# Pre-summed adjacency counts on the vector engine for the mask and count units, with the count units and bias matmul moved later in the layer-0 schedule

A Trainium2 kernel in raw Bass, reviewed for correctness before it was run.

## The reference

~~~python
import numpy as np
import jax
import jax.numpy as jnp
def _softmax(x, axis=-1):
    return jax.nn.softmax(x, axis=axis)
def _gelu(x):
    return jax.nn.gelu(x, approximate=True)
def _silu(x):
    return jax.nn.silu(x)
def _sigmoid(x):
    return jax.nn.sigmoid(x)
def _layernorm(x, axis=-1, eps=1e-05):
    m = jnp.mean(x, axis=axis, keepdims=True)
    v = jnp.var(x, axis=axis, keepdims=True)
    return (x - m) / jnp.sqrt(v + eps)
def _scatter_add(tgt, idx, src, axis=0):
    return tgt.at[idx].add(src)
def _segment_sum(src, seg, n):
    return jax.ops.segment_sum(src, seg, n)
kernel_name = 'mk_gnn_preln_d2_gnn_r32_8db48f'
def setup_inputs(seed: int=0):
    np.random.seed(seed)
    _w = jnp.asarray
    def _rec_inputs():
        import jax
        import jax.numpy as jnp
        _gk = jax.random.key(seed)
        x = -6.415e-05 + 1 * jax.random.normal(jax.random.fold_in(_gk, 1), (625, 512), jnp.float32)
        src = jax.random.randint(jax.random.fold_in(_gk, 2), (10000,), 0, 625, jnp.int32)
        dst = jax.random.randint(jax.random.fold_in(_gk, 3), (10000,), 0, 625, jnp.int32)
        _o = jnp.argsort(dst, stable=True)
        src = src[_o]
        dst = dst[_o]
        edge_type_3 = jax.random.randint(jax.random.fold_in(_gk, 13), (10000,), 0, 3, jnp.int32)
        node_type_3 = jax.random.randint(jax.random.fold_in(_gk, 14), (625,), 0, 3, jnp.int32)
        return (x, src, dst, edge_type_3, node_type_3)
    x, src, dst, edge_type_3, node_type_3 = _rec_inputs()
    def _L0_gnn_setup():
        import jax, jax.numpy as jnp
        import numpy as np
        N_NODES = 625
        N_EDGES = 150000
        D_IN = 512
        D_OUT = 512
        N_REL = 3
        N_NT = 3
        key = jax.random.key(seed)
        ks = jax.random.split(key, 8)
        x = jax.random.normal(ks[0], (N_NODES, D_IN), dtype=jnp.float32)
        W_rel = jax.random.normal(ks[1], (N_REL, D_IN, D_OUT), dtype=jnp.float32) * 0.02
        b_rel = jnp.zeros((N_REL, D_OUT), dtype=jnp.float32)
        W_self = jax.random.normal(ks[2], (N_NT, D_IN, D_OUT), dtype=jnp.float32) * 0.02
        b_self = jnp.zeros((N_NT, D_OUT), dtype=jnp.float32)
        edge_src = jax.random.randint(ks[3], (N_EDGES,), 0, N_NODES, dtype=jnp.int32)
        edge_dst = jax.random.randint(ks[4], (N_EDGES,), 0, N_NODES, dtype=jnp.int32)
        edge_type = jax.random.randint(ks[5], (N_EDGES,), 0, N_REL, dtype=jnp.int32)
        node_type = jax.random.randint(ks[6], (N_NODES,), 0, N_NT, dtype=jnp.int32)
        return {'x': x, 'W_rel': W_rel, 'b_rel': b_rel, 'W_self': W_self, 'b_self': b_self, 'edge_src': edge_src, 'edge_dst': edge_dst, 'edge_type': edge_type, 'node_type': node_type}
    _L0_gnn_all = _L0_gnn_setup()
    _L0_gnn_in = {k: v for k, v in _L0_gnn_all.items() if k in ('W_rel', 'b_rel', 'W_self', 'b_self')}
    del _L0_gnn_all
    def _L1_gnn_setup():
        import jax, jax.numpy as jnp
        import numpy as np
        from math import sqrt
        N = 50000
        E = 25000
        D_EMB = 512
        DK = 64
        DV = 64
        HEADS = 8
        def _attention_message(Q, K, V, senders, receivers, n_nodes):
            scale = 1.0 / sqrt(Q.shape[-1])
            scores = jnp.einsum('ehd,ehd->eh', Q[receivers], K[senders]) * scale
            smax = jax.ops.segment_max(scores, receivers, num_segments=n_nodes)
            ex = jnp.exp(scores - smax[receivers])
            denom = jax.ops.segment_sum(ex, receivers, num_segments=n_nodes)
            att = ex / denom[receivers]
            out = jax.ops.segment_sum(att[:, :, None] * V[senders], receivers, num_segments=n_nodes)
            return (out, att)
        key = jax.random.key(seed)
        k1, k2, k3, k4 = jax.random.split(key, 4)
        x = jax.random.normal(k1, (N, D_EMB), dtype=jnp.float32)
        edge_index = jax.random.randint(k2, (2, E), 0, N, dtype=jnp.int64)
        out_qkv = (2 * DK + DV) * HEADS
        W_qkv = jax.random.normal(k3, (out_qkv, D_EMB), dtype=jnp.float32) / sqrt(D_EMB)
        b_qkv = jnp.zeros((out_qkv,), dtype=jnp.float32)
        W_ff = jax.random.normal(k4, (D_EMB, DV * HEADS), dtype=jnp.float32) / sqrt(DV * HEADS)
        b_ff = jnp.zeros((D_EMB,), dtype=jnp.float32)
        return {'x': x, 'edge_index': edge_index, 'W_qkv': W_qkv, 'b_qkv': b_qkv, 'W_ff': W_ff, 'b_ff': b_ff}
    _L1_gnn_all = _L1_gnn_setup()
    _L1_gnn_in = {k: v for k, v in _L1_gnn_all.items() if k in ('W_qkv', 'b_qkv', 'W_ff', 'b_ff')}
    del _L1_gnn_all
    return {'x': x, 'src': src, 'dst': dst, 'edge_type_3': edge_type_3, 'node_type_3': node_type_3, 'L0_gnn_W_rel': _L0_gnn_in['W_rel'], 'L0_gnn_b_rel': _L0_gnn_in['b_rel'], 'L0_gnn_W_self': _L0_gnn_in['W_self'], 'L0_gnn_b_self': _L0_gnn_in['b_self'], 'L1_gnn_W_qkv': _L1_gnn_in['W_qkv'], 'L1_gnn_b_qkv': _L1_gnn_in['b_qkv'], 'L1_gnn_W_ff': _L1_gnn_in['W_ff'], 'L1_gnn_b_ff': _L1_gnn_in['b_ff']}
def reference(x, src, dst, edge_type_3, node_type_3, L0_gnn_W_rel, L0_gnn_b_rel, L0_gnn_W_self, L0_gnn_b_self, L1_gnn_W_qkv, L1_gnn_b_qkv, L1_gnn_W_ff, L1_gnn_b_ff):
    import jax
    import jax.numpy as jnp
    def _L0_gnn_ref(x, W_rel, b_rel, W_self, b_self, edge_src, edge_dst, edge_type, node_type):
        import jax, jax.numpy as jnp
        import numpy as np
        N_NODES = 625
        N_EDGES = 150000
        D_IN = 512
        D_OUT = 512
        N_REL = 3
        N_NT = 3
        xr = jnp.einsum('nd,rde->rne', x, W_rel)
        msg = xr[edge_type, edge_src] + b_rel[edge_type]
        agg = jax.ops.segment_sum(msg, edge_dst, num_segments=N_NODES)
        xs = jnp.einsum('nd,tde->tne', x, W_self)
        h_self = xs[node_type, jnp.arange(N_NODES)] + b_self[node_type]
        return jax.nn.relu(h_self + agg)
    def _L1_gnn_ref(x, edge_index, W_qkv, b_qkv, W_ff, b_ff):
        import jax, jax.numpy as jnp
        import numpy as np
        from math import sqrt
        N = 50000
        E = 25000
        D_EMB = 512
        DK = 64
        DV = 64
        HEADS = 8
        def _attention_message(Q, K, V, senders, receivers, n_nodes):
            scale = 1.0 / sqrt(Q.shape[-1])
            scores = jnp.einsum('ehd,ehd->eh', Q[receivers], K[senders]) * scale
            smax = jax.ops.segment_max(scores, receivers, num_segments=n_nodes)
            ex = jnp.exp(scores - smax[receivers])
            denom = jax.ops.segment_sum(ex, receivers, num_segments=n_nodes)
            att = ex / denom[receivers]
            out = jax.ops.segment_sum(att[:, :, None] * V[senders], receivers, num_segments=n_nodes)
            return (out, att)
        n_nodes = x.shape[0]
        qkv = x @ W_qkv.T + b_qkv
        Q, K, V = jnp.split(qkv, [DK * HEADS, 2 * DK * HEADS], axis=-1)
        Q = Q.reshape(n_nodes, HEADS, DK)
        K = K.reshape(n_nodes, HEADS, DK)
        V = V.reshape(n_nodes, HEADS, DV)
        senders, receivers = (edge_index[0], edge_index[1])
        msg, _ = _attention_message(Q, K, V, senders, receivers, n_nodes)
        out = msg.reshape(n_nodes, HEADS * DV) @ W_ff.T + b_ff
        return out
    edge_index = jnp.stack([src, dst])
    h = jnp.maximum(_layernorm(x, axis=-1), 0.0)
    x = x + _L0_gnn_ref(h, L0_gnn_W_rel, L0_gnn_b_rel, L0_gnn_W_self, L0_gnn_b_self, src, dst, edge_type_3, node_type_3)
    h = jnp.maximum(_layernorm(x, axis=-1), 0.0)
    x = x + _L1_gnn_ref(h, edge_index, L1_gnn_W_qkv, L1_gnn_b_qkv, L1_gnn_W_ff, L1_gnn_b_ff)
    return x
_drawn_inputs = setup_inputs
def setup_inputs(seed=0):
    import zlib
    import numpy as np
    out = dict(_drawn_inputs(seed))
    spreads = {'L0_gnn_b_rel': (0.0, 0.1),
     'L0_gnn_b_self': (0.0, 0.1),
     'L1_gnn_b_qkv': (0.0, 0.1),
     'L1_gnn_b_ff': (0.0, 0.1)}
    factors = {}
    for name, (base, spread) in spreads.items():
        noise = np.random.default_rng([zlib.crc32(name.encode()), seed]).standard_normal(out[name].shape)
        drawn = base * np.exp(spread * noise) if base else spread * noise
        out[name] = jnp.asarray(drawn.astype(out[name].dtype))
    for name, factor in factors.items():
        out[name] = (out[name] * factor).astype(out[name].dtype)
    return out
~~~

## The kernel before

This version passed the check below.

Parts that the change does not touch are left out, as marked.

~~~python
from contextlib import ExitStack
import concourse.bass as bass
from concourse import mybir
F32 = mybir.dt.float32
F32R = mybir.dt.float32r
F16 = mybir.dt.float16
F8 = mybir.dt.float8e4
U32 = mybir.dt.uint32
I32 = mybir.dt.int32
ALU = mybir.AluOpType
ACT = mybir.ActivationFunctionType
AX = mybir.AxisListType
P = 128
BIG = 1.0e30
EPS = 1e-5
EXACT16 = 2048
def gnn_kernel(nc, x_d, src_d, dst_d, etype_d, ntype_d, wrel_d, brel_d, wself_d, bself_d,
               wqkv_d, bqkv_d, wff_d, bff_d, out_d):
    N, D = x_d.shape
    E = src_d.shape[0]
    R = wrel_d.shape[0]
    T = wself_d.shape[0]
    DK = 64
    H = D // DK
    KD = D // P
    NT = -(-N // P)
    NP = NT * P
    LAST = N - (NT - 1) * P
    EVEN = LAST // 16 * 16
    EL = 125
    EC = E // EL
    WIN = 32
    NW = NP // WIN
    G, F = 6, 1
    PIPE_FROM, PIPE_OVER = 8, 11
    HALF = NP // 2
    NK = N + N % 2
    KEY_COLS = (HALF, NK - HALF)
    SORTED = NT + T - 1
    SP = SORTED * P
    KEYS = NT * R * WIN
    SCALE = float(DK) ** -0.5
    BG = 32
    BROWS = 2 * BG + R + T
    NS, NPR = 3, 6
    assert (N, D, E, R, T) == (625, 512, 10000, 3, 3) and EC * EL == E
    with ExitStack() as ctx:
        def sb(name, shape, dt):
            return ctx.enter_context(nc.sbuf_tensor(name, shape, dt))
        def sem(name):
            return ctx.enter_context(nc.semaphore(name))
# ... lines 52 to 89 left out
        Z_BYTES = 2 * KD * NP * 4
        W_BYTES = 2 * KD * D * 4
        RAW_BYTES = KD * D * 4
        ctx.enter_context(nc.sbuf_tensor("arena", [P, 167936 // 4], F32))
# ... lines 94 to 104 left out
        zT = [place("zT_even", o_z0, [P, 2, KD, NP], F32R), place("zT_odd", o_z1, [P, 2, KD, NP], F32R)]
        h2T = place("h2T", o_z1, [P, 2, KD, NP], F32R)
        w_hl = [place(f"w_hl{i}", o_w + i * W_BYTES, [P, 2, KD, D], F32R) for i in range(2)]
        raw = [place(f"raw{i}", o_raw + i * RAW_BYTES, [P, KD, D], F32) for i in range(2)]
        h16 = place("h16", o_r4, [P, 2, NT, D], F16)
        adjT = place("adjT", o_r4 + 10240, [P, NT, R, NP], F16)
        adjT_res = place("adjT_res", o_r4 + 29440, [P, NT, R, NP], F8)
        key_hot = place("key_hot", o_r4 + 39040, [P, 2, G, KEYS], F16)
        row_hot = place("row_hot", o_r4 + 50560, [P, 2, G, P], F16)
        further_key = place("further_key", o_r4 + 53632, [P, F, KEYS], F16)
        further_row = place("further_row", o_r4 + 54592, [P, F, P], F16)
        iota = place("iota", o_r4 + 54848, [P, KEYS], F16)
        picked = place("picked", o_r4 + 55808, [P, 2, NW * G], F32)
        picked_row = place("picked_row", o_r4 + 61504, [P, NW * G], F16)
        pick = place("pick", o_r4 + 56768, [EC, NW, G], F32)
        pick_iota = place("pick_iota", o_r4 + 57248, [EC, NW, G], F32)
        tiles_i = place("tiles_i", o_r4 + 57728, [EC, 2, EL], I32)
        mcount = place("mcount", o_r4 + 39040, [P, 2, 512], F32)
        edges_f = place("edges_f", o_r4 + 58752, [EC, 3, EL], F32)
        below = place("below", o_r4 + 60256, [P, P], F32)
        ones = place("ones", o_r4 + 60768, [P, P], F32)
        bounds = place("bounds", o_r4 + 64000, [1, 3, 32], I32)
        bounds_f = place("bounds_f", o_r4 + 64384, [1, 4, 32], F32)
        tile_iota = place("tile_iota", o_r4 + 61280, [P, 8], F32)
        full = place("full", o_r4 + 61312, [P, NT], F32)
        above = place("above", o_r4 + 61344, [P, T, NT], F32)
        place_f = place("place_f", o_r4 + 61408, [P, NT, T], F32)
        place_n = place("place_n", o_r4 + 61472, [P, NT], F32)
        zero_rows = place("zero_rows", o_ss, [P, D], F32)
        mlog = place("mlog", o_r4 + 43136, [P, 2, 512], F32)
        self_sum = place("self_sum", o_ss, [P, NT, D], F32)
        in0 = place("in0", o_z0, [P, NT, D], F32)
        wqkvT = place("wqkvT", o_r4, [P, 2, KD, 3 * D], F32R)
        wffT = place("wffT", o_r4 + 49152, [P, 2, KD, D], F32R)
        q_st = place("q_st", o_z0, [P, H, NP], F32R)
        k_hi = place("k_hi", o_z0 + 20480, [P, H, NP], F32R)
        k_lo = place("k_lo", o_z0 + 40960, [P, H, NP], F32R)
        v_sb = place("v_sb", o_z0 + 61440, [P, NT, D], F32)
# ... lines 143 to 149 left out
        sorted_d = nc.dram_tensor("sorted_rows", [SP, D], F32, kind="Internal").ap()
        self_d = nc.dram_tensor("self_rows", [SP, D], F32, kind="Internal").ap()
        norm_hl = place("norm_hl", o_r4 + 35328, [P, 2, H, DK], F32R)
        banks = ctx.enter_context(nc.psum_tensor("banks", [P, 8, 512], F32))
# ... lines 154 to 185 left out
        s_self = sem("s_self")
        s_var = sem("s_var")
        s_factor = sem("s_factor")
        s_std = sem("s_std")
        s_y0 = sem("s_y0")
        s_y = sem("s_y")
        s_h16hi = sem("s_h16hi")
        s_whi = sem("s_whi")
        s_wlo = sem("s_wlo")
        s_unit = sem("s_unit")
        s_uhi = sem("s_uhi")
        s_ufree = sem("s_ufree")
        s_gemm = sem("s_gemm")
        s_acc = sem("s_acc")
        s_mc = sem("s_mc")
        s_ln = sem("s_ln")
        s_h16lo = sem("s_h16lo")
        s_mask = sem("s_mask")
        s_qk = sem("s_qk")
        s_qhi = sem("s_qhi")
        s_kcp = sem("s_kcp")
        s_kcl = sem("s_kcl")
        s_kcd = sem("s_kcd")
        s_sc = sem("s_sc")
        s_smax = sem("s_smax")
        s_exp = sem("s_exp")
        s_tr = sem("s_tr")
        s_pta = sem("s_pta")
        s_ptd = sem("s_ptd")
        s_pv = sem("s_pv")
        s_norm = sem("s_norm")
        s_rb = sem("s_rb")
        s_rsb = sem("s_rsb")
        s_msg = sem("s_msg")
        s_mhi = sem("s_mhi")
        s_mlo = sem("s_mlo")
        s_ff = sem("s_ff")
        s_xb = sem("s_xb")
        s_fin = sem("s_fin")
        s_out = [sem("s_out0"), sem("s_out1")]
        def z_units(r):
            return [("z", r, dt, half) for dt in range(KD) for half in range(2)]
        schedule = [("cnt", 0, 0), ("cnt", 1, 0)] + z_units(0) + z_units(1)
        for it in range(NT):
            schedule += [("gemm", 0, it), ("m", it, 0), ("m", it, 1)]
        schedule += z_units(2)
        wt_units = [("wt", g, kt) for g in range(3) for kt in range(KD)]
        for it in range(NT):
            schedule += [("gemm", 1, it)] + wt_units[3 * it:3 * it + 3]
        schedule += [("wt", 3, 0), ("wt", 3, 1)]
        for it in range(NT):
            schedule += [("gemm", 2, it), ("sum", it)]
            if it >= 2:
                schedule.append(("h2T", it - 2, 0))
            schedule.append(("ln", it))
            if it == 0:
                schedule += [("wt", 3, 2), ("wt", 3, 3)]
        schedule += [("v", 0, 0), ("v", 1, 0), ("h2T", 3, 0), ("v", 2, 0), ("h2T", 4, 0), ("v", 3, 0), ("v", 4, 0)]
        schedule += [("k", a, half) for a in range(KD) for half in range(2)]
        schedule += [("q", a, half) for a in range(KD) for half in range(2)]
        ring = [u for u in schedule if u[0] not in ("gemm", "sum", "ln")]
        number = {u: n for n, u in enumerate(ring)}
        def bank(u):
            return banks[:, 5 + number[u] % 3, :]
# ... lines 250 to 259 left out
        m_units = [u for u in ring if u[0] == "m"]
        def m_cols(part):
            return (0, 4 * P) if part == 0 else (4 * P, P)
        TURN, PV, RB, FF, FF_STEP = 3.2, 2.8, 10.8, 2.2, 0.3
# ... lines 264 to 271 left out
        for it in range(NT):
            msg_at = max(pv_at[(it + 1) * KD - 1], it * H + RB) + 0.1
            placed += [((it + 1) * H, "norm", it), (it * H + RB, "rb", it)]
            if it < NT - 1:
                placed += [(msg_at, "msg", it * KD + a) for a in range(KD)]
                placed += [(msg_at + FF + FF_STEP * kt, "ff", it * KD + kt) for kt in range(KD)]
                placed.append((msg_at + FF + FF_STEP * (KD - 1) + 0.1, "out", it))
            else:
                pair_at = [max(pv_at[it * KD + a // 2 * 2 + 1], it * H + RB) + 0.1 for a in range(KD)]
                placed += [(pair_at[a], "msg", it * KD + a) for a in range(KD)]
                placed += [(pair_at[-1] + FF_STEP * kt, "ff", it * KD + kt) for kt in range(KD)]
                placed.append((pair_at[-1] + FF_STEP * KD, "out", it))
        attention = [(kind, n) for _, kind, n in sorted(placed, key=lambda step: step[0])]
        KCOPY = [(a, hh) for a in range(KD) for hh in range(2)]
        KCOPY_DVE = [(a, 1) for a in range(KD - 2, KD)]
        KCOPY_POOL = [c for c in KCOPY if c not in KCOPY_DVE]
        def pv_place(it, a):
            return banks[:, 4, a * P:(a + 1) * P] if it < NT - 1 else banks[:, a, 0:P]
        def split_count(n):
            return 4 * min(n, KD) + 2 * max(n - KD, 0)
        WINDOW_CHUNKS, PICK, PICKED, BOUNDS, EDGE_KEYS, MASKS, BIASES = 3, 6, 7, 10, 11, 14, 16
        BIASES_IN = 9 * 16
        FILLS = 25
        b_raw = ybuf[0:BROWS, 0, :]
        block = ctx.enter_context(nc.Block())
        @block.sync
        def _(sp):
            sp.dma_start(edges_i[:, 1, :], dst_d.rearrange("(c p) -> c p", p=EL)).then_inc(s_dst, 16)
            sp.dma_start(edges_i[:, 0, :], src_d.rearrange("(c p) -> c p", p=EL)).then_inc(s_edges, 16)
            sp.wait_ge(s_fill, 2)
            sp.dma_start(xs[:, 0:NT - 1, :], x_d[0:(NT - 1) * P, :].rearrange("(t p) d -> p t d", p=P)
                         ).then_inc(s_x, 16)
            sp.dma_start(xs[0:EVEN, NT - 1, :], x_d[(NT - 1) * P:(NT - 1) * P + EVEN, :]).then_inc(s_x, 16)
            sp.dma_start(xs[EVEN:LAST, NT - 1, :], x_d[(NT - 1) * P + EVEN:N, :]).then_inc(s_x, 16)
            sp.wait_ge(s_x, 48)
            def self_weights(t):
                sp.dma_start(w_self[:, t * KD * D:(t + 1) * KD * D].rearrange("p (k n) -> p k n", k=KD),
                             wself_d[t].rearrange("(k p) n -> p k n", p=P)).then_inc(s_wself[t], 16)
            self_weights(0)
# ... lines 311 to 316 left out
            for q in range(R + 4):
# ... lines 318 to 323 left out
                elif q >= 2:
                    sp.wait_ge(s_unit, number[("wt", q - 2 - R, KD - 1)] + 1)
                if q < R:
                    w = wrel_d[q].rearrange("(k p) n -> p k n", p=P)
# ... lines 328 to 332 left out
            for it in range(NT):
                rows = P if it < NT - 1 else EVEN
                sp.wait_ge(s_fin, it + 1)
                sp.dma_start(out_d[it * P:it * P + rows, :], ybuf[0:rows, it % 2, :]).then_inc(s_out[it % 2], 16)
            it = NT - 1
            sp.dma_start(out_d[it * P + EVEN:N, :], ybuf[EVEN:LAST, it % 2, :]).then_inc(s_out[it % 2], 16)
# ... lines 339 to 341 left out
        def _(pool):
# ... lines 343 to 360 left out
            pool.wait_ge(s_fill, 4)
            nc.gpsimd.tensor_copy(ident16[:], ident[:]).then_inc(s_fill, 1)
            nc.gpsimd.tensor_copy(ident_r[:], ident[:]).then_inc(s_ident, 1)
            nc.gpsimd.memset(zero_rows[:], 0.0).then_inc(s_fill, 1)
# ... lines 365 to 372 left out
            nc.gpsimd.affine_select(out=below[:], in_=ones[:], compare_op=ALU.is_gt, fill=0.0, base=0,
                                    pattern=[[1, P]], channel_multiplier=-1).then_inc(s_fill, 1)
            nc.gpsimd.memset(sel6[:], 0.0).then_inc(s_fill, 1)
            nc.gpsimd.memset(mask6[:], 0.0).then_inc(s_fill, 1)
            nc.gpsimd.memset(eps_c[:], EPS).then_inc(s_fill, 1)
            pool.wait_ge(s_fill, 20)
            for r in range(R):
                nc.gpsimd.memset(sel6[:, r, r:BROWS:BG], 1.0).then_inc(s_fill, 1)
            def weights_lo(q, kt):
                pool.wait_ge(s_whi, q + 1)
                nc.gpsimd.tensor_tensor(w_hl[q % 2][:, 1, kt], raw[q % 2][:, kt],
                                        w_hl[q % 2][:, 0, kt].bitcast(F32), ALU.subtract).then_inc(s_wlo, 1)
            pool.wait_ge(s_place, 1)
            pool.wait_ge(s_zero, 16)
# ... lines 387 to 403 left out
            for n, u in enumerate(m_units):
                _, it, part = u
                c0, cn = m_cols(part)
                pool.wait_ge(s_ln, n + 1)
                pool.wait_ge(s_ufree, number[u] + 1)
                nc.gpsimd.tensor_tensor(mask_add[:, it, c0:c0 + cn], mask_add[:, it, c0:c0 + cn],
                                        mlog[:, n % 2, 0:cn], ALU.subtract).then_inc(s_mask, 1)
            for kt in range(KD):
                weights_lo(2, kt)
            for it in range(NT):
                pool.wait_ge(s_bias, BIASES_IN)
                pool.wait_ge(s_y, it + 1)
                nc.gpsimd.tensor_tensor(xs[:, it, :], xs[:, it, :], bff_rows[:], ALU.add).then_inc(s_xb, 1)
            pool.wait_ge(s_xb, NT)
            for n, (a, hh) in enumerate(KCOPY_POOL):
# ... lines 419 to 422 left out
                nc.gpsimd.tensor_copy(k_lo[other:other + 64, 2 * a + hh, 0:NK],
                                      k_lo[me:me + 64, 2 * a + hh, 0:NK].bitcast(F32)).then_inc(s_kcl, 1)
            pool.wait_ge(s_kcl, len(KCOPY_POOL))
            for n in range(NT * KD):
                it, a = divmod(n, KD)
# ... lines 428 to 431 left out
        def _(act):
            act.dma_start(edges_i[:, 2, :], etype_d.rearrange("(c p) -> c p", p=EL)).then_inc(s_edges, 16)
            act.wait_ge(s_fill, 1)
            act.dma_start(ntype_i[0:NT - 1, :], ntype_d[0:(NT - 1) * P].rearrange("(t p) -> t p", p=P)
# ... lines 436 to 443 left out
            def weights_hi(q):
                act.wait_ge(s_raw[q % 2], 16 * (q // 2 + 1))
                if q < 2:
                    act.wait_ge(s_pipe, len(pipe))
                else:
                    act.wait_ge(s_gemm, q - 1)
                nc.scalar.activation(w_hl[q % 2][:, 0], raw[q % 2][:], ACT.Copy).then_inc(s_whi, 1)
            def standard_deviation(layer, t0, t1, count):
                act.wait_ge(s_var, count)
                nc.scalar.activation(rstd[:, layer, t0:t1, 0], mv[:, layer, t0:t1, 1], ACT.Sqrt,
                                     bias=eps_c[:]).then_inc(s_std, 1)
            def store_window(w):
                act.wait_ge(s_slot, G * (w + 1))
                nc.scalar.activation(adjT[:, :, :, w * WIN:(w + 1) * WIN],
                                     banks[:, w % 2, 0:NT * R * WIN].rearrange("p (t r i) -> p t r i", t=NT, r=R),
                                     ACT.Copy).then_inc(s_adj, 1)
            act.wait_ge(s_fill, FILLS)
            nc.scalar.activation(warm[:, 0:1], eps_c[:], ACT.Sqrt)
# ... lines 462 to 477 left out
            def unit_part(u):
                kind = u[0]
                if kind not in ("z", "wt", "h2T", "q", "k"):
                    return
                act.wait_ge(s_unit, number[u] + 1)
                if kind == "h2T":
                    it = u[1]
# ... lines 485 to 494 left out
                elif kind == "wt":
                    _, g, kt = u
                    if u == ("wt", 0, 0):
                        act.wait_ge(s_mask, len(m_units))
                    to = wqkvT[:, 0, kt, g * D:(g + 1) * D] if g < 3 else wffT[:, 0, kt, :]
                    ins = nc.scalar.activation(to, bank(u), ACT.Copy)
# ... lines 501 to 523 left out
            for w in range(NW):
# ... lines 525 to 528 left out
                if w == 4:
                    act.wait_ge(s_bias, BIASES_IN)
                    nc.scalar.activation(bhl[:], b_raw, ACT.Copy).then_inc(s_bhi, 1)
                if 9 <= w < 9 + NT:
                    h16_hi(w - 9)
            weights_hi(0)
            n_ln = 0
            for u in schedule:
# ... lines 537 to 547 left out
                if u[0] == "ln":
# ... lines 549 to 551 left out
                    if it >= 2:
                        act.wait_ge(s_unit, number[("h2T", it - 2, 0)] + 1)
                    nc.scalar.activation(ybuf[:, it % 2, :], xs[:, it, :], ACT.Identity, bias=shift[:, 1, it:it + 1],
                                         scale=rstd[:, 1, it, 1:2]).then_inc(s_y, 1)
# ... lines 556 to 606 left out
        def _(dve):
# ... lines 608 to 642 left out
            nc.vector.scalar_tensor_tensor(out=edges_f[:, 0, :], in0=tiles_i[:, 0, :], scalar=-float(P),
                                           in1=edges_i[:, 0, :], op0=ALU.mult, op1=ALU.add).then_inc(s_keys, 1)
            nc.vector.tensor_scalar(edges_f[:, 1, :], edges_f[:, 1, :], 1.0, None, ALU.add).then_inc(s_keys, 1)
            dve.wait_ge(s_prep, 2)
            nc.vector.tensor_tensor(pick[:], pick_iota[:],
# ... lines 648 to 717 left out
            def hot_group(w):
                par = w % 2
                if w >= 2:
                    dve.wait_ge(s_slot, G * (w - 1))
                nc.vector.tensor_tensor(row_hot[:, par], iota[:, 0:P].unsqueeze(1).broadcast_to([P, G, P]),
                                        picked_row[:, w * G:(w + 1) * G].unsqueeze(2).broadcast_to([P, G, P]),
# ... lines 724 to 727 left out
            def all_groups():
                with dve.If(widest > G):
                    dve.wait_ge(s_adj, NW)
                    for w in range(NW):
                        lo = dve.value_load(bounds[0:1, 0, w:w + 1], min_val=0, max_val=EC)
# ... lines 733 to 741 left out
                        counts = banks[:, w % 2, 0:KEYS].rearrange("p (t r i) -> p t r i", t=NT, r=R)
                        nc.vector.tensor_copy(adjT[:, :, :, w * WIN:(w + 1) * WIN], counts).then_inc(s_copied, 1)
                        dve.wait_ge(s_copied, w + 1)
                        nc.vector.tensor_tensor(
                            adjT_res[:, :, :, w * WIN:(w + 1) * WIN], counts, adjT[:, :, :, w * WIN:(w + 1) * WIN],
                            ALU.subtract, saturate=False).then_inc(s_stored, 1)
                nc.vector.engine_nop().then_inc(s_whole, 1)
            def unit_part(u):
                kind = u[0]
                b = bank(u)
                dve.wait_ge(s_unit, number[u] + 1)
                if u in act_done:
                    dve.wait_ge(s_uhi, act_done[u])
                if kind == "h2T":
                    it = u[1]
                    nc.vector.scalar_tensor_tensor(
                        out=h2T[:, 1, :, it * P:(it + 1) * P], in0=b.rearrange("p (k i) -> p k i", k=KD), scalar=0.0,
                        in1=h2T[:, 0, :, it * P:(it + 1) * P].bitcast(F32), op0=ALU.max, op1=ALU.subtract
                    ).then_inc(s_ufree, 1)
                elif kind == "cnt":
                    half = u[1]
# ... lines 763 to 765 left out
                    nc.vector.tensor_tensor(cnt6[lo_rows, cols], b[lo_rows, 0:HALF],
                                            cnt6[lo_rows, cols].bitcast(F32), ALU.subtract).then_inc(s_ufree, 1)
                elif kind == "z":
                    _, r, dt, half = u
                    cols = slice(half * HALF, (half + 1) * HALF)
                    nc.vector.tensor_tensor(zT[r % 2][:, 1, dt, cols], b[:, 0:HALF],
                                            zT[r % 2][:, 0, dt, cols].bitcast(F32), ALU.subtract
                                            ).then_inc(s_ufree, 1)
                elif kind == "wt":
                    _, g, kt = u
                    to = (lambda part: wqkvT[:, part, kt, g * D:(g + 1) * D]) if g < 3 else \
                         (lambda part: wffT[:, part, kt, :])
                    nc.vector.tensor_tensor(to(1), b, to(0).bitcast(F32), ALU.subtract).then_inc(s_ufree, 1)
                elif kind == "m":
                    _, it, part = u
# ... lines 781 to 786 left out
                    nc.vector.tensor_scalar(mask_add[:, it, c0:c0 + cn], b[:, 0:cn], 0.0, BIG,
                                            ALU.is_equal, ALU.mult).then_inc(s_ufree, 1)
                elif kind == "v":
                    jt = u[1]
                    dve.wait_ge(s_bias, BIASES_IN)
                    nc.vector.tensor_tensor(v_sb[:, jt, :], b, bv_rows[:], ALU.add).then_inc(s_ufree, 1)
                elif kind == "q":
                    nc.vector.engine_nop().then_inc(s_ufree, 1)
                    if u[2] == 1 and u[1] < KD - 1:
                        split_q(u[1])
                else:
                    nc.vector.engine_nop().then_inc(s_ufree, 1)
                    if u[2] == 1:
                        split_k(u[1])
# ... lines 801 to 847 left out
            for w in range(NW):
                if w == 3:
                    dve.wait_ge(s_keys, EDGE_KEYS)
                    widest = dve.value_load(bounds[0:1, 2, NW:NW + 1], min_val=1, max_val=EC)
                if w < NW - 2:
                    hot_group(w + 2)
                if w == 4:
                    masks()
                if w == 8:
                    biases()
                if w == 10:
                    dve.wait_ge(s_bhi, 1)
                    nc.vector.tensor_tensor(bhl[BG:BG + R + T, :], b_raw[BG:BG + R + T, :],
                                            bhl[BG:BG + R + T, :].bitcast(F32), ALU.subtract).then_inc(s_blo, 1)
            all_groups()
            for u in schedule:
                if u[0] == "sum":
                    it = u[1]
                    dve.wait_ge(s_self, 16 * NT)
                    dve.wait_ge(s_acc, it + 1)
                    chain(nc.vector.tensor_tensor(self_sum[:, it, :], banks[:, it, :], self_sum[:, it, :],
                                                  ALU.add))
                    chain(nc.vector.scalar_tensor_tensor(out=xs[:, it, :], in0=self_sum[:, it, :], scalar=0.0,
                                                         in1=xs[:, it, :], op0=ALU.max, op1=ALU.add))
                    statistics(1, it).then_inc(s_var, 1)
                elif u[0] == "ln":
                    it = u[1]
                    dve.wait_ge(s_std, 2 + it)
                    factors(1, it, it + 1)
                elif u[0] != "gemm":
                    unit_part(u)
            for step in attention:
                kind, n = step
                if kind == "smax":
                    it, h = divmod(n, H)
# ... lines 883 to 931 left out
        def _(pe):
            mm = nc.tensor.matmul
            PASSES = ((0, 0), (0, 1), (1, 0))
# ... lines 935 to 941 left out
            mm(banks[0:EC, 3, 64:64 + NW], win_c[:, 2:3].broadcast_to([NW, EC]), ident[0:NW, 0:NW], start=True,
               stop=True, skip_group_check=True).then_inc(s_prep, 1)
            pe.wait_ge(s_keys, PICK)
            for k in range(2):
# ... lines 946 to 961 left out
            def first_chunks(w):
                if w >= 2:
                    pe.wait_ge(s_adj, w - 1)
                for k in range(G):
                    pe.wait_ge(s_hot, w * G + k + 1)
                    mm(banks[:, w % 2, 0:KEYS], row_hot[:, w % 2, k, :], key_hot[:, w % 2, k, :],
                       start=(k == 0), stop=True, skip_group_check=True).then_inc(s_slot, 1)
            first_chunks(0)
            pe.wait_ge(s_type, 1 + T)
# ... lines 971 to 978 left out
            def all_chunks():
                with pe.If(widest > G):
                    pe.wait_ge(s_adj, NW)
                    for w in range(NW):
                        count = pe.value_load(bounds[0:1, 2, w:w + 1], min_val=1, max_val=EC)
# ... lines 984 to 987 left out
                        with pe.Fori(0, count, F):
                            pe.wait_ge(s_further, pe.snap(filled, min_val=1, max_val=1 << 20))
                            pe.reg_add(filled, filled, F)
                            for k in range(F):
                                mm(banks[:, w % 2, 0:KEYS], further_row[:, k, :], further_key[:, k, :],
                                   start=False, stop=True, skip_group_check=True).then_inc(s_taken, 1)
                        mm(banks[:, w % 2, 500:501], ident16[:], ident16[:, 0:1], start=False, stop=True,
                           skip_group_check=True).then_inc(s_again, 1)
            def pipe_unit(u):
                kind, t = u
                n = pipe_no[u]
                if n >= 3:
                    pe.wait_ge(s_pcopy, n - 2)
                if kind == "turn":
                    pe.wait_ge(s_hs[0 if t < 2 else 1], 16)
                    for kt in range(KD):
                        ins = nc.tensor.transpose(pipe_bank(u)[:, kt * P:(kt + 1) * P], hs[:, t, kt * P:(kt + 1) * P],
                                                  ident[:])
                else:
                    pe.wait_ge(s_wself[min(t, T - 1)], 16)
                    pe.wait_ge(s_pcopy, pipe_no[("turn", t)] + 1)
                    for kt in range(KD):
                        ins = mm(pipe_bank(u), hsT[:, t % 4, kt, :], w_self[:, bass.ds(offsets[t] + kt * D, D)],
                                 start=(kt == 0), stop=(kt == KD - 1))
                ins.then_inc(s_pipe, 1)
            def take_bank(u):
                if number[u] == 0:
                    pe.wait_ge(s_keys, BIASES)
                if number[u] >= 3:
                    pe.wait_ge(s_ufree, number[u] - 2)
            def unit(u):
                kind = u[0]
                take_bank(u)
                b = bank(u)
                if kind == "h2T":
                    it = u[1]
                    pe.wait_ge(s_y, it + 1)
                    rows = ybuf[:, it % 2, :]
                    for kt in range(KD):
                        ins = nc.tensor.transpose(b[:, kt * P:(kt + 1) * P], rows[:, kt * P:(kt + 1) * P], ident[:])
                elif kind == "cnt":
                    half = u[1]
                    cols = slice(half * HALF, (half + 1) * HALF)
                    if half == 0:
                        pe.wait_ge(s_adj, NW)
                        pe.wait_ge(s_whole, 1)
                        pe.wait_ge(s_keys, MASKS)
                        pe.wait_ge(s_fill, FILLS)
                    for it in range(NT):
                        a, z = max(it * P, half * HALF), min((it + 1) * P, (half + 1) * HALF)
                        if a < z:
                            mm(b[0:BROWS, a - half * HALF:z - half * HALF], mask6[:, it, :],
                               ident16[:, a - it * P:z - it * P], start=(a == half * HALF), stop=False,
                               skip_group_check=True)
                    with pe.If(widest > EXACT16 // EL):
                        for r in range(R):
                            for jt in range(NT):
                                mm(b[0:BROWS, 0:HALF], sel6[:, r, :], adjT_res[:, jt, r, cols], start=False,
                                   stop=False, skip_group_check=True)
                    for r in range(R):
                        for jt in range(NT):
                            ins = mm(b[0:BROWS, 0:HALF], sel6[:, r, :], adjT[:, jt, r, cols], start=False,
                                     stop=(r == R - 1 and jt == NT - 1), skip_group_check=True)
                elif kind == "z":
                    _, r, dt, half = u
                    cols = slice(half * HALF, (half + 1) * HALF)
                    if (r, dt, half) == (0, 0, 0):
                        pe.wait_ge(s_h16lo, NT)
                    feats = slice(dt * P, (dt + 1) * P)
                    pairs = [(p, jt) for jt in range(NT) for p in range(2)]
                    def add(adj, pick, start, stop):
                        for n, (p, jt) in enumerate(pick):
                            ins = mm(b[:, 0:HALF], h16[:, p, jt, feats], adj[:, jt, r, cols],
                                     start=(start and n == 0), stop=(stop and n == len(pick) - 1),
                                     skip_group_check=True)
                        return ins
                    add(adjT, pairs[:-1], True, False)
                    with pe.If(widest > EXACT16 // EL):
                        add(adjT_res, pairs, False, False)
                    ins = add(adjT, pairs[-1:], False, True)
                elif kind == "m":
                    _, it, part = u
                    tiles = range(4) if part == 0 else range(4, NT)
                    items = [(r, jt) for jt in tiles for r in range(R)]
                    def add(adj, pick, start, stop):
                        for n, (r, jt) in enumerate(pick):
                            rows = (jt - tiles[0]) * P
                            ins = mm(b[:, rows:rows + P], adj[:, jt, r, it * P:(it + 1) * P], ident16[:],
                                     start=(start and n == 0), stop=(stop and n == len(pick) - 1),
                                     skip_group_check=True)
                        return ins
                    add(adjT, items[:-1], True, False)
                    with pe.If(widest > EXACT16 // EL):
                        add(adjT_res, items, False, False)
                    ins = add(adjT, items[-1:], False, True)
                elif kind == "wt":
                    _, g, kt = u
                    q = R + g
                    pe.wait_ge(s_raw[q % 2], 16 * (q // 2 + 1))
                    for o in range(4):
                        ins = nc.tensor.transpose(b[:, o * P:(o + 1) * P], raw[q % 2][:, o, kt * P:(kt + 1) * P],
                                                  ident[:])
                elif kind in ("q", "k"):
                    _, a, half = u
                    o = (0 if kind == "q" else D) + a * P
                    cn = KEY_COLS[half] if kind == "k" else HALF
                    if u == ("k", 0, 0):
                        pe.wait_ge(s_ufree, number[("h2T", NT - 1, 0)] + 1)
                    n = 0
                    for kt in range(KD):
# ... lines 1098 to 1102 left out
                else:
                    pe.wait_ge(s_ufree, number[("h2T", u[1], 0)] + 1)
                    ins = gemm(b, h2T, u[1], wqkvT, 2 * D, D)
                ins.then_inc(s_unit, 1)
            def gemm(to, lhs, it, weights, c0, cn, start=True):
                n = 0
                for kt in range(KD):
# ... lines 1110 to 1126 left out
                if w == 6:
                    pe.wait_ge(s_bias, BIASES_IN)
                    nc.tensor.transpose(banks[:, 5, 0:3 * KD], bqkv_r[:], ident[0:3 * KD, 0:3 * KD]
                                        ).then_inc(s_prep, 1)
            all_chunks()
            for u in schedule:
                if u[0] in ("sum", "ln"):
                    continue
                if u[0] != "gemm":
                    unit(u)
                    continue
                _, r, it = u
                if it == 0:
                    pe.wait_ge(s_wlo, KD * (r + 1))
                    pe.wait_ge(s_ufree, number[("z", r, KD - 1, 1)] + 1)
                if r == 0:
                    if it == 0:
                        pe.wait_ge(s_blo, 1)
                    mm(banks[:, it, :], cnt6[:, it * P:(it + 1) * P], bhl[:], start=True, stop=False,
                       skip_group_check=True)
                ins = gemm(banks[:, it, :], zT[r % 2], it, w_hl[r % 2], 0, D, start=False)
                if r == R - 1:
                    ins.then_inc(s_acc, 1)
                elif it == NT - 1:
                    ins.then_inc(s_gemm, 1)
            for step in attention:
                kind, n = step
                if kind == "score":
                    it, h = divmod(n, H)
                    if n < H and n % 2 == 0:
                        pe.wait_ge(s_qk, split_count(KD + n // 2 + 1))
                        pe.wait_ge(s_qhi, 2 * (n // 2 + 1))
                    if n == 0:
                        pe.wait_ge(s_kcp, 2 * KD)
                        pe.wait_ge(s_kcl, len(KCOPY_POOL))
                        pe.wait_ge(s_kcd, len(KCOPY_DVE))
                    if n >= 2:
                        pe.wait_ge(s_smax, n - 1)
# ... lines 1165 to 1170 left out
                elif kind == "turn":
                    pe.wait_ge(s_exp, (4 * n + 3) // NT + 1)
                    if n == 0:
                        pe.wait_ge(s_ufree, len(ring))
                    if n >= 2:
                        pe.wait_ge(s_pta if n % 2 == 0 else s_ptd, n // 2)
                    for i in range(4):
                        h, jt = divmod(4 * n + i, NT)
# ... lines 1179 to 1226 left out
INPUTS = ["x", "src", "dst", "edge_type_3", "node_type_3", "L0_gnn_W_rel", "L0_gnn_b_rel", "L0_gnn_W_self",
          "L0_gnn_b_self", "L1_gnn_W_qkv", "L1_gnn_b_qkv", "L1_gnn_W_ff", "L1_gnn_b_ff"]
def kernel(**inputs):
# ... lines 1230 to 1234 left out
    for name in INPUTS:
        a = np.ascontiguousarray(inputs[name])
        arrays[f"in_{name}_dram"] = a
        args.append(nc.dram_tensor(f"in_{name}_dram", a.shape, mybir.dt.from_np(a.dtype), kind="ExternalInput").ap())
    shape = inputs["x"].shape
    args.append(nc.dram_tensor("out_0_dram", shape, F32, kind="ExternalOutput").ap())
# ... lines 1241 to 1244 left out
~~~

## The change

The mask units and the count units ran one matmul for every (relation, source tile) pair of the adjacency counts. The change lets the vector engine, beside the first two rounds of z units, add the counts over relations into `rel_sum` and over source tiles into `src_sum`, in space that the one-hot buffers no longer need. PE then runs one matmul per source tile for a mask and three for a count, and the many-edges case keeps the full form under `If`/`Else`. The count units move behind the masks, so the bias matmul joins the accumulation at relation 1 instead of opening it.

~~~diff
--- before.py
+++ after.py
@@ -119,8 +119,10 @@
         pick = place("pick", o_r4 + 56768, [EC, NW, G], F32)
         pick_iota = place("pick_iota", o_r4 + 57248, [EC, NW, G], F32)
         tiles_i = place("tiles_i", o_r4 + 57728, [EC, 2, EL], I32)
         mcount = place("mcount", o_r4 + 39040, [P, 2, 512], F32)
+        rel_sum = place("rel_sum", o_r4 + 47360, [P, NT, NP], F16)
+        src_sum = place("src_sum", o_r4 + 53760, [P, R, NP], F16)
         edges_f = place("edges_f", o_r4 + 58752, [EC, 3, EL], F32)
         below = place("below", o_r4 + 60256, [P, P], F32)
         ones = place("ones", o_r4 + 60768, [P, P], F32)
         bounds = place("bounds", o_r4 + 64000, [1, 3, 32], I32)
@@ -197,8 +199,10 @@
         s_ufree = sem("s_ufree")
         s_gemm = sem("s_gemm")
         s_acc = sem("s_acc")
         s_mc = sem("s_mc")
+        s_rsum = sem("s_rsum")
+        s_ssum = sem("s_ssum")
         s_ln = sem("s_ln")
         s_h16lo = sem("s_h16lo")
         s_mask = sem("s_mask")
         s_qk = sem("s_qk")
@@ -224,12 +228,12 @@
         s_fin = sem("s_fin")
         s_out = [sem("s_out0"), sem("s_out1")]
         def z_units(r):
             return [("z", r, dt, half) for dt in range(KD) for half in range(2)]
-        schedule = [("cnt", 0, 0), ("cnt", 1, 0)] + z_units(0) + z_units(1)
+        schedule = z_units(0) + z_units(1)
         for it in range(NT):
             schedule += [("gemm", 0, it), ("m", it, 0), ("m", it, 1)]
-        schedule += z_units(2)
+        schedule += [("cnt", 0, 0), ("cnt", 1, 0)] + z_units(2)
         wt_units = [("wt", g, kt) for g in range(3) for kt in range(KD)]
         for it in range(NT):
             schedule += [("gemm", 1, it)] + wt_units[3 * it:3 * it + 3]
         schedule += [("wt", 3, 0), ("wt", 3, 1)]
@@ -291,8 +295,9 @@
             return 4 * min(n, KD) + 2 * max(n - KD, 0)
         WINDOW_CHUNKS, PICK, PICKED, BOUNDS, EDGE_KEYS, MASKS, BIASES = 3, 6, 7, 10, 11, 14, 16
         BIASES_IN = 9 * 16
         FILLS = 25
+        RSUMS, SSUMS = NT * (R - 1), R * (NT - 1)
         b_raw = ybuf[0:BROWS, 0, :]
         block = ctx.enter_context(nc.Block())
         @block.sync
         def _(sp):
@@ -859,9 +864,35 @@
                     dve.wait_ge(s_bhi, 1)
                     nc.vector.tensor_tensor(bhl[BG:BG + R + T, :], b_raw[BG:BG + R + T, :],
                                             bhl[BG:BG + R + T, :].bitcast(F32), ALU.subtract).then_inc(s_blo, 1)
             all_groups()
+            def relation_sum(n):
+                jt, step = divmod(n, R - 1)
+                if step:
+                    dve.wait_ge(s_rsum, n)
+                nc.vector.tensor_tensor(rel_sum[:, jt, :], adjT[:, jt, 0, :] if step == 0 else rel_sum[:, jt, :],
+                                        adjT[:, jt, step + 1, :], ALU.add).then_inc(s_rsum, 1)
+            def source_sum(n):
+                r, step = divmod(n, NT - 1)
+                if step:
+                    dve.wait_ge(s_ssum, n)
+                nc.vector.tensor_tensor(src_sum[:, r, :], adjT[:, 0, r, :] if step == 0 else src_sum[:, r, :],
+                                        adjT[:, step + 1, r, :], ALU.add).then_inc(s_ssum, 1)
+            def sums_beside(u):
+                n = z_units(0).index(u) if u[1] == 0 else KD * 2 + z_units(1).index(u)
+                if n == 0:
+                    dve.wait_ge(s_slot, G * NW)
+                if n < RSUMS // 2:
+                    relation_sum(2 * n)
+                    relation_sum(2 * n + 1)
+                elif n - RSUMS // 2 < SSUMS:
+                    source_sum(n - RSUMS // 2)
+                if n == 4 * KD - 1:
+                    for m in range(n - RSUMS // 2 + 1, SSUMS):
+                        source_sum(m)
             for u in schedule:
+                if u[0] == "z" and u[1] < 2:
+                    sums_beside(u)
                 if u[0] == "sum":
                     it = u[1]
                     dve.wait_ge(s_self, 16 * NT)
                     dve.wait_ge(s_acc, it + 1)
@@ -1011,8 +1042,10 @@
                                  start=(kt == 0), stop=(kt == KD - 1))
                 ins.then_inc(s_pipe, 1)
             def take_bank(u):
                 if number[u] == 0:
+                    pe.wait_ge(s_adj, NW)
+                    pe.wait_ge(s_whole, 1)
                     pe.wait_ge(s_keys, BIASES)
                 if number[u] >= 3:
                     pe.wait_ge(s_ufree, number[u] - 2)
             def unit(u):
@@ -1028,10 +1061,9 @@
                 elif kind == "cnt":
                     half = u[1]
                     cols = slice(half * HALF, (half + 1) * HALF)
                     if half == 0:
-                        pe.wait_ge(s_adj, NW)
-                        pe.wait_ge(s_whole, 1)
+                        pe.wait_ge(s_ssum, SSUMS)
                         pe.wait_ge(s_keys, MASKS)
                         pe.wait_ge(s_fill, FILLS)
                     for it in range(NT):
                         a, z = max(it * P, half * HALF), min((it + 1) * P, (half + 1) * HALF)
@@ -1041,14 +1073,19 @@
                                skip_group_check=True)
                     with pe.If(widest > EXACT16 // EL):
                         for r in range(R):
                             for jt in range(NT):
-                                mm(b[0:BROWS, 0:HALF], sel6[:, r, :], adjT_res[:, jt, r, cols], start=False,
-                                   stop=False, skip_group_check=True)
-                    for r in range(R):
-                        for jt in range(NT):
-                            ins = mm(b[0:BROWS, 0:HALF], sel6[:, r, :], adjT[:, jt, r, cols], start=False,
-                                     stop=(r == R - 1 and jt == NT - 1), skip_group_check=True)
+                                for part in (adjT_res, adjT):
+                                    ins = mm(b[0:BROWS, 0:HALF], sel6[:, r, :], part[:, jt, r, cols], start=False,
+                                             stop=(part is adjT and r == R - 1 and jt == NT - 1),
+                                             skip_group_check=True)
+                        ins.then_inc(s_unit, 1)
+                    with pe.Else():
+                        for r in range(R):
+                            ins = mm(b[0:BROWS, 0:HALF], sel6[:, r, :], src_sum[:, r, cols], start=False,
+                                     stop=(r == R - 1), skip_group_check=True)
+                        ins.then_inc(s_unit, 1)
+                    return
                 elif kind == "z":
                     _, r, dt, half = u
                     cols = slice(half * HALF, (half + 1) * HALF)
                     if (r, dt, half) == (0, 0, 0):
@@ -1068,19 +1105,25 @@
                 elif kind == "m":
                     _, it, part = u
                     tiles = range(4) if part == 0 else range(4, NT)
                     items = [(r, jt) for jt in tiles for r in range(R)]
-                    def add(adj, pick, start, stop):
-                        for n, (r, jt) in enumerate(pick):
+                    if u == m_units[0]:
+                        pe.wait_ge(s_rsum, RSUMS)
+                    with pe.If(widest > EXACT16 // EL):
+                        for adj in (adjT, adjT_res):
+                            for n, (r, jt) in enumerate(items):
+                                rows = (jt - tiles[0]) * P
+                                ins = mm(b[:, rows:rows + P], adj[:, jt, r, it * P:(it + 1) * P], ident16[:],
+                                         start=(adj is adjT and n == 0),
+                                         stop=(adj is adjT_res and n == len(items) - 1), skip_group_check=True)
+                        ins.then_inc(s_unit, 1)
+                    with pe.Else():
+                        for jt in tiles:
                             rows = (jt - tiles[0]) * P
-                            ins = mm(b[:, rows:rows + P], adj[:, jt, r, it * P:(it + 1) * P], ident16[:],
-                                     start=(start and n == 0), stop=(stop and n == len(pick) - 1),
-                                     skip_group_check=True)
-                        return ins
-                    add(adjT, items[:-1], True, False)
-                    with pe.If(widest > EXACT16 // EL):
-                        add(adjT_res, items, False, False)
-                    ins = add(adjT, items[-1:], False, True)
+                            ins = mm(b[:, rows:rows + P], rel_sum[:, jt, it * P:(it + 1) * P], ident16[:],
+                                     start=(jt == tiles[0]), stop=(jt == tiles[-1]), skip_group_check=True)
+                        ins.then_inc(s_unit, 1)
+                    return
                 elif kind == "wt":
                     _, g, kt = u
                     q = R + g
                     pe.wait_ge(s_raw[q % 2], 16 * (q // 2 + 1))
@@ -1138,14 +1181,15 @@
                 _, r, it = u
                 if it == 0:
                     pe.wait_ge(s_wlo, KD * (r + 1))
                     pe.wait_ge(s_ufree, number[("z", r, KD - 1, 1)] + 1)
-                if r == 0:
+                if r == 1:
                     if it == 0:
                         pe.wait_ge(s_blo, 1)
-                    mm(banks[:, it, :], cnt6[:, it * P:(it + 1) * P], bhl[:], start=True, stop=False,
+                        pe.wait_ge(s_ufree, number[("cnt", 1, 0)] + 1)
+                    mm(banks[:, it, :], cnt6[:, it * P:(it + 1) * P], bhl[:], start=False, stop=False,
                        skip_group_check=True)
-                ins = gemm(banks[:, it, :], zT[r % 2], it, w_hl[r % 2], 0, D, start=False)
+                ins = gemm(banks[:, it, :], zT[r % 2], it, w_hl[r % 2], 0, D, start=(r == 0))
                 if r == R - 1:
                     ins.then_inc(s_acc, 1)
                 elif it == NT - 1:
                     ins.then_inc(s_gemm, 1)
~~~

## The check

The check is the build for the chip, then a run in the instruction-level simulator with its race detector on. The run must end, and the outputs must be finite and agree with the reference within bounds. The ways it can end:

A. it passes
B. a data race: two accesses to the same memory (SBUF, PSUM or DRAM) that nothing orders, a PSUM bank conflict among them
C. a semaphore race: a wait that different increments can meet, or an increment or clear that is not ordered with a wait and can change what the wait sees
D. deadlock or hang: instructions wait on each other for ever, whether the build finds the cycle, the simulator stops, or the run times out
E. NaN or inf turns up in an output or on the way
F. wrong values: finite, but they differ from the reference by more than the check allows
G. a read of memory that was never written or still holds another tile's data, or an access out of bounds
H. the build refuses the kernel: no space, an operand or instruction that the hardware rules do not allow, or a check of the builder such as low-precision accumulation
I. the chip stops the program with an error

## The review, before the run

**Placement.** `rel_sum` is 5·640·2 = 6400 bytes, at 47360..53760 of the r4 region. `src_sum` is 3840 bytes, at 53760..57600.
- They overlie the tail of `key_hot`, `row_hot`, `further_*`, `iota`, `picked`, `pick` and part of `pick_iota`.
- `mlog` ends at 47232 and `tiles_i` starts at 57728, so neither is touched.
- PE's last reads of `key_hot` and `row_hot` are closed by `dve.wait_ge(s_slot, G * NW)`, which is 120.
- The later overwrite by `wqkvT`/`wffT` comes after `wt` units, which PE issues after the mask and count units. Safe.

**Who writes `adjT`, who reads it.** ACT writes it in `store_window(w)`: wait `s_slot >= G * (w + 1)`, copy out of PSUM, then increment `s_adj`. The new reader is DVE: `relation_sum(0)` reads `adjT[:, 0, 0, :]` and `adjT[:, 0, 1, :]`, all 640 columns.
- DVE's only new wait before that is `s_slot >= 120`. That is a PE semaphore; it says the counts are in PSUM, not that ACT has stored them.
- `store_window(19)` waits for the same value 120 and then writes columns 608..639. ACT and DVE are released together.
- PE's `first_chunks(19)` waits only for `s_adj >= 18`, so through PE only windows 0..17 are known stored. Windows 18 and 19, columns 576..639, are unordered against the DVE read.

**Could another line order it?**
- DVE's only visible wait on `s_adj` stands inside `with dve.If(widest > G)` in `all_groups`.
- A window holds about 512 edges in chunks of 125, so it touches five or six chunks. Seven would need at least 627 edges, about five sigma out. With G = 6 the branch is not taken.
- The DVE code from the window loop through `all_groups` to `sums_beside` shows no other wait on a later ACT result. The s_bhi wait at `w == 10` comes from ACT at w = 4.
- `take_bank` gained `pe.wait_ge(s_adj, NW)`, but that protects PE only, and `sums_beside(u)` runs before `unit_part(u)` waits on `s_unit`.

Per the Trainium skill's architecture overview, engines run in parallel and only semaphores order them. This is an unordered write and read of SBUF. If DVE wins, it may also read never-written bytes of the last window. `wait_ge(s_adj, NW)` would have covered both needs, since ACT's own wait implies `s_slot` 120.

**Counts.**
- RSUMS = 10: trips n = 0..4 issue two relation sums each.
- SSUMS = 12: trips 5..15 issue source sums 0..10, and n = 15 adds number 11. PE's waits on 10 and 12 can be met; no deadlock.
- Chained steps wait `s_rsum >= n` or `s_ssum >= n`. Fine.
- `s_unit` rises once in either branch, and the early `return` avoids a second increment.

**PSUM.**
- Mask units: `start` on the first tile clears the bank's bits, and the other tiles overwrite disjoint columns. Correct.
- Count units: `mask6` still opens the bank and the three sums accumulate on it.
- Layer 0: relation 0 now opens each bank with `start=(r == 0)`. The bias at r = 1 uses `start=False` after waiting for `s_blo` and the ufree of `("cnt", 1, 0)`. Correct.
- Banks 0 and 1 are free of ACT readers through `s_adj >= NW` in `take_bank`.

**Numerics.** The Else branch holds when widest <= 16, so at most 2000 edges per window. Both sums stay at or below 2048 and are exact in fp16.

**Build.** `pe.Else()` is not seen elsewhere in the shown code, a small risk. Two more semaphores and an fp16 `tensor_tensor` look ordinary.

**Least trust.** The `n == 0` wait in `sums_beside`.

Chances: A 6%, B 80%, C 1%, D 1%, E 4%, F 2%, G 2%, H 4%, I 0%.

Forecast: B

## The result

The version failed with a data race.

~~~text
RaceCondition: Single-core race (core 0)
READ(adjT_60) without proper synchronization with prior op WRITE(adjT_60) which is Activation instruction #59, but this READ is only synchronized with Activation instructions through #57.
Prior Instruction I-476 : ACT Activation wait:S[s_slot]>=114 out=[dt.float16@adjT_60_set+576:[[9600, 128], [640, 15], [1, 32]]] in=[dt.float32@banks_set:[[4096, 128], [1, 480]], 0, 1, 0] func=ActivationFunctionType.Copy  update:S[s_adj]++1
Current Instruction I-2136 : DVE TensorTensor wait:S[s_slot]>=120 out=[dt.float16@rel_sum_73_set:[[3200, 128], [1, 640]]] in=[dt.float16@adjT_60_set:[[9600, 128], [1, 640]], dt.float16@adjT_60_set+640:[[9600, 128], [1, 640]]] op=AluOpType.add  update:S[s_rsum]++1
~~~

## The repair

A later version passed the same check. Against the failing version:

~~~diff
--- before.py
+++ after.py
@@ -875,18 +875,19 @@
                 r, step = divmod(n, NT - 1)
                 if step:
                     dve.wait_ge(s_ssum, n)
                 nc.vector.tensor_tensor(src_sum[:, r, :], adjT[:, 0, r, :] if step == 0 else src_sum[:, r, :],
                                         adjT[:, step + 1, r, :], ALU.add).then_inc(s_ssum, 1)
             def sums_beside(u):
                 n = z_units(0).index(u) if u[1] == 0 else KD * 2 + z_units(1).index(u)
                 if n == 0:
                     dve.wait_ge(s_slot, G * NW)
+                    dve.wait_ge(s_adj, NW)
                 if n < RSUMS // 2:
                     relation_sum(2 * n)
                     relation_sum(2 * n + 1)
                 elif n - RSUMS // 2 < SSUMS:
                     source_sum(n - RSUMS // 2)
                 if n == 4 * KD - 1:
                     for m in range(n - RSUMS // 2 + 1, SSUMS):
                         source_sum(m)
             for u in schedule:
~~~

## Why

**The fault.** The change gives DVE a new reader of `adjT` without ordering it against that buffer's writer. `relation_sum(0)` computes `adjT[:, jt, 0, :]` plus `adjT[:, jt, step + 1, :]`, so with `jt = 0` it reads all 640 columns of relations 0 and 1. ACT writes those columns 32 at a time in `store_window(w)`, which ends with `.then_inc(s_adj, 1)`. The only wait added before the first sum is `dve.wait_ge(s_slot, G * NW)`.

`s_slot` is raised by PE in `first_chunks`. At 120 it says that all 20 windows have been counted into PSUM, so PE is done with `key_hot` and `row_hot`. It does not say that ACT has copied the counts into SBUF.

**The arithmetic of the message.** The prior instruction waits for `s_slot` at 114. `store_window` waits for `G * (w + 1)`, and 6 · 19 = 114, so this is the store of w = 18. Its output offset of 576 is 18 · 32, which agrees. The current instruction waits for 120, has `rel_sum` as output, and reads `adjT` at offsets 0 and 640. That is the first relation sum, and it overlaps the store in columns 576..607 of relations 0 and 1 of source tile 0.

The ordering that did exist ran through PE. `first_chunks(w)` waits for `s_adj` at `w - 1`, so for w = 19 it waits for 18, which covers the stores of w = 0..17. DVE inherits that by waiting for the last matmul. This fits the report that the read is ordered against ACT only up to a point just before the w = 18 store. The store of w = 19, columns 608..639, is in the same position. It waits for the same 120 that releases DVE, but the tool named only the first pair.

The other waits on `s_adj` did not help. `pe.wait_ge(s_adj, NW)`, new in `take_bank`, reaches DVE through `s_unit`, but `unit_part(u)` waits for that after `sums_beside(u)` has issued the first trip's two relation sums. DVE's own wait in the code shown stands inside `with dve.If(widest > G)`, and the report is consistent with that branch not being taken. Before the change, PE was the reader of `adjT` for counts and masks, and it waited for `s_adj` at NW.

**The repair.** One line, `dve.wait_ge(s_adj, NW)`, follows the `s_slot` wait. Each of the 20 stores raises `s_adj` once, so 20 means that every column of `adjT` has landed before the first sum is issued. Later sums follow in DVE's program order behind that wait. This orders the accesses for real and does not merely quiet the checker.

It cannot close a cycle in the code shown. ACT's stores wait for PE's counting, and DVE has already issued its one-hot groups for all windows before it reaches this line.

The repair changes nothing else, and the repaired version passed. The placement of the sums, the moved count units, the `If`/`Else` forms and the later bias matmul therefore did not need changing to pass this check.

**What is not settled.** The evidence does not show whether DVE actually overtook ACT in the simulator, or what values would have come out. It does not show which ACT instruction stands between #57 and #59, because lines are left out. The `s_slot` wait may be implied by the new one, since the last store itself waits for 120; a version without it was not run.

## On a chip

It could do harm on a chip: the Trainium skill's architecture overview says engines run in parallel and unsynchronised access to the same memory is a real hazard. If DVE reached columns 576..639 before ACT had stored them, whatever bytes lay there would enter source tile 0 of `rel_sum`, which feeds the masks. The sums from the second trip on, `src_sum` among them, come after `unit_part(u)` has waited for `s_unit`, which PE raises after its own wait for `s_adj` at NW, so they are ordered. Whether the timing would let that happen is not shown by any run.

## The review in hindsight

The review was right in letter and place. The deciding step was to ask which engine raises the semaphore in the new wait: "That is a PE semaphore; it says the counts are in PSUM, not that ACT has stored them."

It then followed the indirect path through `first_chunks(19)`, found that only windows 0..17 were known stored, and so predicted columns 576..639. The report's offset of 576 and wait of 114 match the first of those two windows.

It also closed the way out through `all_groups` by estimating that `widest` stays at six or below, and noted that the new wait in `take_bank` does not help the first sums, because `sums_beside(u)` runs before `unit_part(u)` waits on `s_unit`. The wait it proposed is the line the repair adds. No real flaw shows.

## What to carry to other kernels

When work moves to another engine, list the inputs of the moved instruction and find, for each, a wait on that engine for the semaphore its writer raises, or for one that another engine raises after its own wait for that semaphore. A wait for the stage before the writer does not prove that the writer has finished. Ordering inherited through a double-buffered third engine usually lags by the buffer depth, so check the last trips, here windows 18 and 19. A wait inside a conditional block orders nothing on the path that skips it.
